# A change to a kernel

A Trainium2 kernel in Tile for eight cores. Each change is traced through the code before it is run; then its result is given, and at the end why.

## The inputs

From the reference program:

~~~python
kernel_name = 'mk_prb_d2_jaxref_r8_f9c1cd'
~~~

The reference program's inputs, by name, type and shape, before any split over the cores:

~~~text
L0_attn_x: bfloat16 [32, 256, 128]
L0_attn_Wq: bfloat16 [128, 128]
L0_attn_bq: bfloat16 [128]
L0_attn_Wdown: bfloat16 [128, 32]
L0_attn_bdown: bfloat16 [32]
L0_attn_Wup: bfloat16 [32, 256]
L0_attn_bup: bfloat16 [256]
L0_attn_Wout: bfloat16 [128, 128]
L0_attn_bout: bfloat16 [128]
L0_ffn_W_gate: bfloat16 [128, 8]
L0_ffn_W_in: bfloat16 [8, 128, 512]
L0_ffn_b_in: bfloat16 [8, 512]
L0_ffn_W_out: bfloat16 [8, 512, 128]
L0_ffn_b_out: bfloat16 [8, 128]
L1_attn_W_in: bfloat16 [128, 384]
L1_attn_b_in: bfloat16 [384]
L1_attn_k0: bfloat16 [1, 128, 128]
L1_attn_k1: bfloat16 [1, 128, 128]
L1_attn_gamma: bfloat16 [128]
L1_attn_beta: bfloat16 [128]
L1_attn_W_out: bfloat16 [128, 128]
L1_attn_b_out: bfloat16 [128]
L1_ffn_gate_w: bfloat16 [8, 128]
L1_ffn_w1: bfloat16 [8, 128, 512]
L1_ffn_b1: bfloat16 [8, 512]
L1_ffn_w2: bfloat16 [8, 512, 128]
L1_ffn_b2: bfloat16 [8, 128]
~~~

## The kernel

This version passes the check below.

~~~python
from contextlib import ExitStack
import ml_dtypes
import numpy as np
import concourse.bass as bass
import concourse.tile as tile
from concourse import mybir
F32 = mybir.dt.float32
BF = mybir.dt.bfloat16
ACT = mybir.ActivationFunctionType
ALU = mybir.AluOpType
AX = mybir.AxisListType
P = 128
NT = 8
NE = 8
EPS = 1e-5
def input_shard_spec():
    return {"L0_attn_x": (("core_a", "core_b", "hbm"), None, None)}
def _dft_tables():
    n = 512
    t = np.arange(256)[:, None].astype(np.float64)
    f = np.arange(256)[None, :].astype(np.float64)
    ang = 2 * np.pi * t * f / n
    alt = (-1.0) ** np.arange(256)
    fa = np.cos(ang)
    fb = -np.sin(ang)
    fb[:, 0] = alt
    fwd = np.concatenate([fa, fb], axis=1)
    ia = 2.0 / n * np.cos(ang)
    ia[:, 0] = 1.0 / n
    ib = -2.0 / n * np.sin(ang)
    ib[:, 0] = alt / n
    inv = np.concatenate([ia, ib], axis=1).T
    fwd2 = fwd.reshape(128, 2, 512)
    fwdk = fwd[:128].reshape(128, 1, 512)
    inv2 = inv.reshape(4, 128, 128, 2).transpose(1, 0, 3, 2)
    return (
        np.concatenate([fwd2.reshape(128, -1), fwdk.reshape(128, -1), inv2.reshape(128, -1)], axis=1)
        .astype(ml_dtypes.bfloat16)
    )
def kernel(tc: tile.TileContext, ins: dict, outs: list) -> None:
    nc = tc.nc
    dft_d = nc.inline_tensor(_dft_tables(), name="dfttab")
    hs_np = np.zeros((P, 16), np.float32)
    hs_np[np.arange(P), np.arange(P) // 8] = 1.0
    cst_d = nc.inline_tensor(np.concatenate([np.eye(P), hs_np], axis=1).astype(ml_dtypes.bfloat16), name="csttab")
    kd = nc.dram_tensor("kd", [2, P, 512], BF)
    with ExitStack() as ctx:
        const = ctx.enter_context(tc.tile_pool(name="const", bufs=1))
        work = ctx.enter_context(tc.tile_pool(name="work", bufs=2))
        big = ctx.enter_context(tc.tile_pool(name="big", bufs=1))
        hpool = ctx.enter_context(tc.tile_pool(name="hp", bufs=3))
        pup = ctx.enter_context(tc.tile_pool(name="pup", bufs=3, space=bass.MemoryType.PSUM))
        pdn = ctx.enter_context(tc.tile_pool(name="pdn", bufs=2, space=bass.MemoryType.PSUM))
        pms = ctx.enter_context(tc.tile_pool(name="pms", bufs=3, space=bass.MemoryType.PSUM))
        x_sb = const.tile([P, NT, P], BF, name="x_sb")
        xr = ins["L0_attn_x"][:, :, :].rearrange("b (p k) d -> p b (k d)", k=2)
        xsv = x_sb[:].rearrange("p (b k) d -> p b (k d)", k=2)
        nc.sync.dma_start(out=xsv[:, 0:2], in_=xr[:, 0:2])
        cst = const.tile([P, P + 16], BF, name="cst")
        nc.scalar.dma_start(out=cst[:], in_=cst_d[:, :])
        identb = cst[:, 0:P]
        hsum = cst[:, P:P + 16]
        wg0 = const.tile([P, NE], BF, name="wg0")
        wq = const.tile([P, P], BF, name="wq")
        wdn = const.tile([P, 32], BF, name="wdn")
        wup = const.tile([32, 256], BF, name="wup")
        wout = const.tile([P, P], BF, name="wout")
        win0 = const.tile([P, NE, 512], BF, tag="w0a", name="win0")
        wou0 = const.tile([P, NE, 4, P], BF, tag="w0b", name="wou0")
        win1 = const.tile([P, NE, 512], BF, name="win1")
        wou1 = const.tile([P, NE, 4, P], BF, name="wou1")
        def load_experts(eng, lo, hi, win, wou, wi_d, wo_d):
            eng.dma_start(out=win[:, lo:hi], in_=wi_d[lo:hi].rearrange("e d m -> d e m"))
            eng.dma_start(
                out=wou[:, lo:hi].rearrange("p e c d -> p e (c d)"),
                in_=wo_d[lo:hi].rearrange("e (p c) d -> p e (c d)", c=4),
            )
        brw = const.tile([16, 512], BF, name="brw")
        NR = 13
        rows = const.tile([NR, P], BF, name="rows")
        nc.vector.memset(rows[:], 0.0)
        nc.scalar.dma_start(out=brw[0:8], in_=ins["L0_ffn_b_in"][:, :])
        load_experts(nc.scalar, 0, 1, win0, wou0, ins["L0_ffn_W_in"], ins["L0_ffn_W_out"])
        nc.sync.dma_start(out=wdn[:], in_=ins["L0_attn_Wdown"][:, :])
        nc.sync.dma_start(out=wup[:], in_=ins["L0_attn_Wup"][:, :])
        nc.sync.dma_start(out=rows[12:13, 0:32], in_=ins["L0_attn_bdown"][None, :])
        nc.sync.dma_start(out=rows[8:9], in_=ins["L0_attn_bq"][None, :])
        nc.sync.dma_start(out=wq[:], in_=ins["L0_attn_Wq"][:, :])
        nc.sync.dma_start(out=wg0[:], in_=ins["L0_ffn_W_gate"][:, :])
        nc.sync.dma_start(out=xsv[:, 2:4], in_=xr[:, 2:4])
        nc.scalar.dma_start(out=brw[8:16], in_=ins["L1_ffn_b1"][:, :])
        nc.scalar.dma_start(out=rows[0:8], in_=ins["L1_ffn_gate_w"][:, :])
        nc.scalar.dma_start(out=rows[10:11], in_=ins["L1_attn_gamma"][None, :])
        nc.scalar.dma_start(out=rows[11:12], in_=ins["L1_attn_beta"][None, :])
        bvr = const.tile([1, 256], BF, name="bvr")
        nc.sync.dma_start(out=bvr[:], in_=ins["L0_attn_bup"][None, :])
        load_experts(nc.sync, 1, 2, win0, wou0, ins["L0_ffn_W_in"], ins["L0_ffn_W_out"])
        for e in (2, 4, 6):
            load_experts(nc.sync, e, e + 2, win0, wou0, ins["L0_ffn_W_in"], ins["L0_ffn_W_out"])
        nc.sync.dma_start(out=wout[:], in_=ins["L0_attn_Wout"][:, :])
        bo0 = const.tile([9, P], BF, name="bo0")
        nc.sync.dma_start(out=bo0[0:8], in_=ins["L0_ffn_b_out"][:, :])
        nc.sync.dma_start(out=bo0[8:9], in_=ins["L0_attn_bout"][None, :])
        def late_loads():
            nc.sync.dma_start(out=bo1[0:8], in_=ins["L1_ffn_b2"][:, :])
            nc.sync.dma_start(out=bo1[8:9], in_=ins["L1_attn_b_out"][None, :])
            nc.sync.dma_start(out=kk[:, 0], in_=ins["L1_attn_k0"][0])
            nc.sync.dma_start(out=kk[:, 1], in_=ins["L1_attn_k1"][0])
            nc.sync.dma_start(out=wi1[:], in_=ins["L1_attn_W_in"][:, :])
            nc.sync.dma_start(out=bi1[:], in_=ins["L1_attn_b_in"][None, :])
            nc.sync.dma_start(out=wo1[:], in_=ins["L1_attn_W_out"][:, :])
            nc.sync.dma_start(out=dft[:], in_=dft_d[:, :])
            for q in range(4):
                load_experts(nc.sync, 2 * q, 2 * q + 2, win1, wou1, ins["L1_ffn_w1"], ins["L1_ffn_w2"])
        bo1 = const.tile([9, P], BF, name="bo1")
        kk = const.tile([P, 2, P], BF, name="kk")
        wi1 = const.tile([P, 384], BF, name="wi1")
        bi1 = const.tile([1, 384], BF, name="bi1")
        wo1 = const.tile([P, P], BF, name="wo1")
        dft = const.tile([P, 2560], BF, name="dft")
        fwd = dft[:, 0:1024].rearrange("p (k f) -> p k f", k=2)
        fwdk = dft[:, 1024:1536]
        inv = dft[:, 1536:2560].rearrange("p (m k t) -> p m k t", m=4, k=2)
        identf = const.tile([P, P], F32, name="identf_s")
        nc.vector.tensor_copy(identf[:], identb)
        ones = const.tile([1, P], BF, name="ones")
        nc.vector.memset(ones[:], 1.0)
        negh = const.tile([P, NT], F32, name="negh")
        nc.gpsimd.memset(negh[:], -0.5)
        def psm(shape, dt=F32):
            return pms.tile(shape, dt, tag="ms", name="ms")
        def rstd(var_ap, n, tag):
            r = work.tile([P, n], F32, tag="rstd" + tag, name="rstd")
            ve = work.tile([P, n], F32, tag="ve" + tag, name="ve")
            nc.vector.tensor_scalar(ve[:], var_ap, EPS, None, ALU.add)
            nc.gpsimd.tensor_tensor(r[:], ve[:], negh[:, 0:n], ALU.pow)
            return r
        def layernorm(src, tag):
            st = work.tile([P, 4, 6], F32, tag="st" + tag, name="st")
            mv = work.tile([P, 4, 2], F32, tag="mv" + tag, name="mv")
            for t in range(4):
                nc.vector.bn_stats(st[:, t], src[:, t])
                nc.vector.bn_aggr(mv[:, t], st[:, t])
            r = rstd(mv[:, :, 1], 4, tag)
            xn = big.tile([P, 4, P], F32, tag="xn" + tag, name="xn", bufs=2)
            for t in range(4):
                nc.vector.tensor_scalar(xn[:, t], src[:, t], mv[:, t, 0:1], r[:, t:t + 1], ALU.subtract, ALU.mult)
            return xn, mv, r
        def transpose_hilo(xn, tag):
            pt = psm([P, 4, P])
            for t in range(4):
                nc.tensor.transpose(pt[:, t], xn[:, t], identf[:])
            hi = big.tile([P, 4 * P], BF, tag="hi" + tag, name="hi", bufs=2)
            lo = big.tile([P, 4 * P], BF, tag="lo" + tag, name="lo", bufs=2)
            nc.scalar.copy(hi[:], pt[:].rearrange("p a b -> p (a b)"))
            nc.vector.tensor_tensor(lo[:], pt[:].rearrange("p a b -> p (a b)"), hi[:], ALU.subtract)
            return hi, lo
        def gate(hi, lo, wg, tag):
            pl = psm([P, 4, NE])
            for t in range(4):
                sl = slice(t * P, (t + 1) * P)
                nc.tensor.matmul(pl[:, t], hi[:, sl], wg, start=True, stop=False)
                nc.tensor.matmul(pl[:, t], lo[:, sl], wg, start=False, stop=True)
            lg = work.tile([P, 4, NE], F32, tag="lg" + tag, name="lg")
            nc.vector.tensor_copy(lg[:], pl[:])
            m8 = work.tile([P, 4, 8], F32, tag="m8" + tag, name="m8")
            for t in range(4):
                nc.vector.max(m8[:, t], lg[:, t])
            df = work.tile([P, 4], F32, tag="df" + tag, name="df")
            nc.vector.tensor_tensor(df[:], m8[:, :, 0], m8[:, :, 1], ALU.subtract)
            th = work.tile([P, 4], F32, tag="th" + tag, name="th")
            nc.scalar.activation(th[:], df[:], ACT.Tanh, scale=0.5)
            w2 = work.tile([P, 4], F32, tag="w2" + tag, name="w2")
            nc.vector.tensor_scalar(w2[:], th[:], -0.5, 0.5, ALU.mult, ALU.add)
            eq = work.tile([P, 4, NE], F32, tag="eq" + tag, name="eq")
            ge = work.tile([P, 4, NE], F32, tag="ge" + tag, name="ge")
            b8 = lambda ap: ap.unsqueeze(2).to_broadcast([P, 4, NE])
            nc.vector.tensor_tensor(eq[:], lg[:], b8(m8[:, :, 0]), ALU.is_equal)
            nc.vector.tensor_tensor(ge[:], lg[:], b8(m8[:, :, 1]), ALU.is_ge)
            nc.vector.tensor_tensor(eq[:], eq[:], b8(th[:]), ALU.mult)
            nc.vector.tensor_tensor(ge[:], ge[:], b8(w2[:]), ALU.mult)
            c = work.tile([P, 4, 9], F32, tag="c" + tag, name="c")
            nc.vector.memset(c[:, :, 8:9], 1.0)
            nc.vector.tensor_tensor(c[:, :, 0:8], eq[:], ge[:], ALU.add)
            pc = psm([9, 4, P])
            for t in range(4):
                nc.tensor.transpose(pc[:, t], c[:, t], identf[:])
            cT = work.tile([9, 4 * P], BF, tag="cT" + tag, name="cT")
            nc.scalar.copy(cT[:], pc[:].rearrange("p a b -> p (a b)"))
            return c, cT
        def moe(hi, c, win, wou, layer, base, last=None, extra=None):
            acc = base
            for e in range(NE):
                h = hpool.tile([P, 4, 512], BF, tag="h", name="h")
                wv = win[:, e].rearrange("d (m c) -> d c m", c=4)
                for ch in range(4):
                    pu = pup.tile([P, 512], F32, tag="up", name="pu")
                    nc.tensor.matmul(pu[:], wv[:, ch], hi[:], start=True, stop=True)
                    nc.scalar.activation(h[:, ch], pu[:], ACT.Gelu, bias=bcol[:, ch, 8 * layer + e:8 * layer + e + 1])
                py = pdn.tile([P, 4, P], F32, tag="dn", name="py")
                for t in range(4):
                    for ch in range(4):
                        nc.tensor.matmul(py[:, t], h[:, ch, t * P:(t + 1) * P], wou[:, e, ch], start=(ch == 0), stop=(ch == 3))
                if last is not None and e == NE - 1:
                    pre = big.tile([P, 4, P], F32, tag="pre", name="pre")
                    nc.vector.tensor_tensor(pre[:], acc[:], extra[:], ALU.add)
                    acc = pre
                    for t in range(4):
                        nc.vector.scalar_tensor_tensor(last[:, t], py[:, t], c[:, t, e:e + 1], acc[:, t], ALU.mult, ALU.add)
                    return None
                z = work.tile([P, 4, P], BF, tag="z", name="z", bufs=3)
                nc.vector.tensor_tensor(z[:], py[:], c[:, :, e:e + 1].to_broadcast([P, 4, P]), ALU.mult)
                nacc = big.tile([P, 4, P], F32, tag="acc", name="acc", bufs=4)
                nc.gpsimd.tensor_tensor(nacc[:], acc if e == 0 else acc[:], z[:], ALU.add)
                acc = nacc
            return acc
        pbc = psm([P, 4, 16], BF)
        bcol = const.tile([P, 4, 16], F32, name="bcol")
        bv4 = brw[:].rearrange("e (m c) -> e c m", c=4)
        for ch in range(4):
            nc.tensor.transpose(pbc[:, ch], bv4[:, ch], identb[0:16, 0:16])
        nc.vector.tensor_copy(bcol[:], pbc[:])
        pr = psm([P, NR], BF)
        nc.tensor.transpose(pr[:, 0:NR], rows[:], identb[0:NR, 0:NR])
        cols = const.tile([P, NR], F32, name="cols")
        nc.vector.tensor_copy(cols[:], pr[:])
        wg1 = const.tile([P, NE], BF, name="wg1")
        nc.vector.tensor_copy(wg1[:], pr[:, 0:8])
        beta_b = const.tile([P, 1], BF, name="beta_b")
        nc.vector.tensor_copy(beta_b[:], pr[:, 11:12])
        kbias = const.tile([P, 1], F32, name="kbias")
        wupk = const.tile([32, P], BF, name="wupk")
        wupv = const.tile([32, P], BF, name="wupv")
        bvp = const.tile([1, P], BF, name="bvp")
        bkp = const.tile([1, P], BF, name="bkp")
        nc.vector.tensor_copy(bkp[:].rearrange("l (d h) -> l d h", d=8), bvr[:].rearrange("l (h two d) -> l two d h", two=2, d=8)[:, 0])
        nc.vector.tensor_copy(wupk[:].rearrange("l (d h) -> l d h", d=8), wup[:].rearrange("l (h two d) -> l two d h", two=2, d=8)[:, 0])
        nc.vector.tensor_copy(wupv[:].rearrange("l (d h) -> l d h", d=8), wup[:].rearrange("l (h two d) -> l two d h", two=2, d=8)[:, 1])
        nc.vector.tensor_copy(bvp[:].rearrange("l (d h) -> l d h", d=8), bvr[:].rearrange("l (h two d) -> l two d h", two=2, d=8)[:, 1])
        pkb = psm([P, 1])
        nc.tensor.matmul(pkb[:], bkp[:], ones[:, 0:1], start=True, stop=True)
        nc.vector.tensor_copy(kbias[:], pkb[:])
        L0 = []
        for hf in range(2):
            xh = x_sb[:, 4 * hf:4 * hf + 4]
            xn, mv, r = layernorm(xh, "a")
            hi, lo = transpose_hilo(xn, "a")
            c, cT = gate(hi, lo, wg0[:], "a")
            pl = psm([32, 512])
            nc.tensor.matmul(pl[:], wdn[:], hi[:], start=True, stop=True)
            latT = work.tile([32, 512], BF, tag="latT", name="latT")
            nc.scalar.activation(latT[:], pl[:], ACT.Identity, bias=cols[0:32, 12:13])
            pk = psm([P, 512])
            nc.tensor.matmul(pk[:], wupk[:], latT[:], start=True, stop=True)
            kT = work.tile([P, 512], BF, tag="kT", name="kT")
            nc.scalar.activation(kT[:], pk[:], ACT.Identity, bias=kbias[:])
            nc.sync.dma_start(out=kd[hf], in_=kT[:])
            ks = []
            for g in range(0, 16, 4):
                kg = big.tile([P, 4, 512], BF, tag="ks", name="ks", bufs=5)
                ks.append(kg)
                base = kd[hf, g:g + 4]
                src = bass.AP(base.tensor, base.offset, [[0, 16], [16 * 512, 8], [1, 4 * 512]])
                nc.sync.dma_start(out=kg[:].rearrange("p g t -> p (g t)"), in_=src)
            pq = psm([P, 512])
            nc.tensor.matmul(pq[:], wq[:], hi[:], start=True, stop=True)
            qT = work.tile([P, 512], BF, tag="qT", name="qT")
            nc.scalar.activation(qT[:], pq[:], ACT.Identity, bias=cols[:, 8:9])
            pv = psm([P, 4, P])
            for t in range(4):
                nc.tensor.matmul(pv[:, t], latT[:, t * P:(t + 1) * P], wupv[:], start=True, stop=False)
                nc.tensor.matmul(pv[:, t], ones[:], bvp[:], start=False, stop=True)
            vt = work.tile([P, 4, P], BF, tag="vt", name="vt")
            nc.scalar.copy(vt[:], pv[:])
            for kg in ks:
                nc.vector.tensor_tensor(kg[:], kg[:], qT[:].unsqueeze(1).to_broadcast([P, 4, 512]), ALU.mult)
            sc = work.tile([P, 4, 16, 16], F32, tag="sc", name="sc", bufs=1)
            for t2 in range(2):
                ps = psm([P, 2, 16, 16])
                for tt in range(2):
                    t = 2 * t2 + tt
                    for g in range(16):
                        nc.tensor.matmul(ps[:, tt, g], ks[g // 4][:, g % 4, t * P:(t + 1) * P], hsum, start=True, stop=True)
                psv = ps[:].rearrange("p t g h -> p t h g")
                mx = work.tile([P, 2, 16], F32, tag="mx", name="mx")
                nc.vector.tensor_reduce(mx[:], psv, AX.X, ALU.max)
                nc.vector.tensor_tensor(sc[:, 2 * t2:2 * t2 + 2], psv, mx[:].unsqueeze(3).to_broadcast([P, 2, 16, 16]), ALU.subtract)
            ex = work.tile([P, 4, 16, 16], BF, tag="ex", name="ex")
            nc.scalar.activation(ex[:], sc[:], ACT.Exp, scale=float(1.0 / np.sqrt(8.0)))
            sm = work.tile([P, 4, 16], F32, tag="sm", name="sm")
            nc.vector.tensor_reduce(sm[:], ex[:], AX.X, ALU.add)
            rc = work.tile([P, 4, 16], F32, tag="rc", name="rc")
            nc.vector.reciprocal(rc[:], sm[:])
            t4 = work.tile([P, 4, P, 4], BF, tag="t4", name="t4", bufs=1)
            for t in range(4):
                pd = big.tile([P, 16, 8, 16], BF, tag="pd", name="pd", bufs=2)
                nc.vector.tensor_tensor(
                    pd[:],
                    ex[:, t].unsqueeze(2).to_broadcast([P, 16, 8, 16]),
                    vt[:, t].rearrange("p (d g) -> p d g", g=16).unsqueeze(1).to_broadcast([P, 16, 8, 16]),
                    ALU.mult,
                )
                pf = pd[:].rearrange("p h d g -> p (h d) g")
                t8 = work.tile([P, P, 8], BF, tag="t8", name="t8")
                nc.vector.tensor_tensor(t8[:], pf[:, :, 0:8], pf[:, :, 8:16], ALU.add)
                nc.vector.tensor_tensor(t4[:, t], t8[:, :, 0:4], t8[:, :, 4:8], ALU.add)
            t4 = t4[:].rearrange("p t c g -> p (t c) g")
            t2_ = work.tile([P, 512, 2], BF, tag="t2", name="t2", bufs=1)
            nc.vector.tensor_tensor(t2_[:], t4[:, :, 0:2], t4[:, :, 2:4], ALU.add)
            t1_ = work.tile([P, 512], F32, tag="t1", name="t1", bufs=1)
            nc.vector.tensor_tensor(t1_[:], t2_[:, :, 0], t2_[:, :, 1], ALU.add)
            ob = work.tile([P, 4, P], BF, tag="ob", name="ob")
            nc.vector.tensor_tensor(
                ob[:].rearrange("p t (h d) -> p (t h) d", d=8),
                t1_[:].rearrange("p (a d) -> p a d", d=8),
                rc[:].rearrange("p t h -> p (t h)").unsqueeze(2).to_broadcast([P, 64, 8]),
                ALU.mult,
            )
            po = psm([P, 4, P], BF)
            for t in range(4):
                nc.tensor.transpose(po[:, t], ob[:, t], identb)
            oT = work.tile([P, 512], BF, tag="oT", name="oT")
            nc.scalar.copy(oT[:], po[:].rearrange("p a b -> p (a b)"))
            pa = psm([P, 4, P])
            for t in range(4):
                sl = slice(t * P, (t + 1) * P)
                nc.tensor.matmul(pa[:, t], cT[:, sl], bo0[:], start=True, stop=False)
                nc.tensor.matmul(pa[:, t], oT[:, sl], wout[:], start=False, stop=True)
            att_o = big.tile([P, 4, P], F32, tag="att_o", name="att_o", bufs=2)
            nc.scalar.copy(att_o[:], pa[:])
            acc = moe(hi, c, win0, wou0, 0, xh)
            x1 = big.tile([P, 4, P], F32, tag="x1", name="x1", bufs=2)
            nc.vector.tensor_tensor(x1[:], att_o[:], acc[:], ALU.add)
            L0.append(x1)
            if hf == 0:
                late_loads()
        wig = const.tile([P, 384], BF, name="wig")
        nc.vector.tensor_scalar(wig[:], wi1[:], cols[:, 10:11], None, ALU.mult)
        pb = psm([1, 384])
        nc.tensor.matmul(pb[:], beta_b[:], wi1[:], start=True, stop=True)
        brow = const.tile([1, 384], BF, name="brow")
        nc.vector.tensor_tensor(brow[:], pb[:], bi1[:], ALU.add)
        pbb = psm([P, 384])
        nc.tensor.matmul(pbb[:], ones[:], brow[:], start=True, stop=True)
        bb = const.tile([P, 384], F32, name="bb")
        nc.scalar.copy(bb[:], pbb[:])
        CT = const.tile([P, 2, 4, 2, P], BF, name="CT")
        for i in range(2):
            pk = psm([P, P], BF)
            nc.tensor.transpose(pk[:], kk[:, i], identb)
            kT_ = work.tile([P, P], BF, tag="kTt", name="kTt")
            nc.scalar.copy(kT_[:], pk[:])
            pf = psm([P, 4, P])
            for m in range(4):
                nc.tensor.matmul(pf[:, m], fwdk[:, m * P:(m + 1) * P], kT_[:], start=True, stop=True)
            nc.scalar.copy(CT[:, i, 0], pf[:, 0:2])
            nc.scalar.copy(CT[:, i, 3], pf[:, 0:2])
            nc.scalar.copy(CT[:, i, 2], pf[:, 2:4])
            nc.vector.tensor_scalar(CT[:, i, 1], pf[:, 2:4], -1.0, None, ALU.mult)
            nc.vector.tensor_copy(CT[0:1, i, 3, 0], pf[0:1, 2])
            nc.vector.memset(CT[0:1, i, 1, 0], 0.0)
            nc.vector.memset(CT[0:1, i, 2, 0], 0.0)
        def conv(src, i):
            ab = work.tile([P, 4, 256], BF, tag="cab", name="cab")
            for m2 in range(2):
                pf = psm([P, 2, 256])
                for mm in range(2):
                    m = 2 * m2 + mm
                    for k in range(2):
                        nc.tensor.matmul(pf[:, mm], fwd[:, k, m * P:(m + 1) * P], src[:, k], start=(k == 0), stop=(k == 1))
                nc.scalar.copy(ab[:, 2 * m2:2 * m2 + 2], pf[:])
            y = work.tile([P, 4, 256], BF, tag="cy", name="cy")
            t1 = work.tile([P, 2, 256], BF, tag="ct1", name="ct1")
            v4 = lambda ap: ap.rearrange("p k (b d) -> p k b d", b=2)
            cb = lambda j: CT[:, i, j].unsqueeze(2).to_broadcast([P, 2, 2, P])
            for o, (ja, jb) in enumerate(((0, 1), (2, 3))):
                yo = y[:, 2 * o:2 * o + 2]
                nc.vector.tensor_tensor(v4(yo), v4(ab[:, 0:2]), cb(ja), ALU.mult)
                nc.vector.tensor_tensor(v4(t1[:]), v4(ab[:, 2:4]), cb(jb), ALU.mult)
                nc.vector.tensor_tensor(yo, yo, t1[:], ALU.add)
            po = psm([P, 2, 256])
            for k in range(2):
                for m in range(4):
                    nc.tensor.matmul(po[:, k], inv[:, m, k], y[:, m], start=(m == 0), stop=(m == 3))
            return po
        every = [const.tile([P, 8, 512], BF, tag="w0" + "ab"[i], name="every%d" % i) for i in range(2)]
        mine = const.tile([P, 2, 4, P], BF, name="mine")
        ov = outs[0][:, :, :].rearrange("(r b) (p k) d -> p r b (k d)", r=8, k=2)
        coll = tc.collective(replica_groups=[list(range(8))], shared_outs=[every[0][:], every[1][:]], sems=2)
        cc = coll.__enter__()
        for hf in range(2):
            x1 = L0[hf]
            xn, mv, r1 = layernorm(x1, "b")
            hi, lo = transpose_hilo(xn, "b")
            c, cT = gate(hi, lo, wg1[:], "b")
            v2 = work.tile([P, 4], F32, tag="v2", name="v2")
            nc.vector.tensor_tensor(v2[:], r1[:], r1[:], ALU.mult)
            nc.vector.tensor_tensor(v2[:], v2[:], mv[:, :, 1], ALU.mult)
            r2 = rstd(v2[:], 4, "b2")
            pj = big.tile([P, 3, 2, 2, P], BF, tag="pj", name="pj")
            for t in range(4):
                pp = psm([P, 384])
                nc.tensor.matmul(pp[:], hi[:, t * P:(t + 1) * P], wig[:], start=True, stop=True)
                nc.vector.scalar_tensor_tensor(pj[:, :, t % 2, t // 2], pp[:].rearrange("p (w d) -> p w d", w=3), r2[:, t:t + 1], bb[:].rearrange("p (w d) -> p w d", w=3), ALU.mult, ALU.add)
            f2 = lambda w: pj[:, w].rearrange("p k b d -> p k (b d)")
            y1 = conv(f2(0), 0)
            z1 = work.tile([P, 2, 256], BF, tag="z1", name="z1")
            nc.vector.tensor_tensor(z1[:], y1[:], f2(1), ALU.mult)
            y2 = conv(z1[:], 1)
            z2 = work.tile([P, 2, 256], BF, tag="z2", name="z2")
            nc.vector.tensor_tensor(z2[:], y2[:], f2(2), ALU.mult)
            pz = psm([P, 4, P], BF)
            for t in range(4):
                nc.tensor.transpose(pz[:, t], z2[:, t % 2, (t // 2) * P:(t // 2 + 1) * P], identb)
            zT = work.tile([P, 512], BF, tag="zT", name="zT")
            nc.scalar.copy(zT[:], pz[:].rearrange("p a b -> p (a b)"))
            pa = psm([P, 4, P])
            for t in range(4):
                sl = slice(t * P, (t + 1) * P)
                nc.tensor.matmul(pa[:, t], cT[:, sl], bo1[:], start=True, stop=False)
                nc.tensor.matmul(pa[:, t], zT[:, sl], wo1[:], start=False, stop=True)
            xs = big.tile([P, 4, P], F32, tag="xs", name="xs")
            nc.gpsimd.tensor_tensor(xs[:], x1[:], xn[:], ALU.add)
            accB = big.tile([P, 4, P], F32, tag="accB", name="accB")
            nc.scalar.copy(accB[:], pa[:])
            moe(hi, c, win1, wou1, 1, xs[:], last=mine[:, hf], extra=accB)
            cc.remote_dma_broadcast_einops(every[hf][:], mine[:, hf].rearrange("p t d -> p (t d)"), remote_sem=cc.sems[hf], repeat="R p f -> S p R f")
            cc.wait_inc(cc.sems[hf], 16, acquire=[every[hf][:]])
            for b in range(2):
                for r2_ in range(2):
                    eng = nc.sync if r2_ else nc.scalar
                    eng.dma_start(out=ov[:, 4 * r2_:4 * r2_ + 4, 2 * hf + b], in_=every[hf][:, 4 * r2_:4 * r2_ + 4].rearrange("p r (b f) -> p r b f", b=2)[:, :, b])
        coll.__exit__(None, None, None)
~~~

## The check

Each version is built for the chip and then run in the instruction-level simulator with its race detector on. The run must end, and the outputs must be finite and agree with the reference within bounds. A version can fail by a data race, a semaphore race, a deadlock, NaN or inf, wrong values, a read of memory that it has not written, or a refusal by the build. The simulator fills memory that was never written with NaN and refuses most reads of bytes that still belong to an earlier tile. Tile gives a tile its slot at its first write; tiles of one tag take their slots in the order in which the code first writes them, while other ready work may be reordered; a deadlock over slots is found when the kernel is built.

## Change 1, to the kernel above

~~~diff
--- before.py
+++ after.py
@@ -81,13 +81,13 @@
         nc.vector.memset(rows[:], 0.0)
         nc.scalar.dma_start(out=brw[0:8], in_=ins["L0_ffn_b_in"][:, :])
         load_experts(nc.scalar, 0, 1, win0, wou0, ins["L0_ffn_W_in"], ins["L0_ffn_W_out"])
+        nc.sync.dma_start(out=xsv[:, 2:4], in_=xr[:, 2:4])
         nc.sync.dma_start(out=wdn[:], in_=ins["L0_attn_Wdown"][:, :])
         nc.sync.dma_start(out=wup[:], in_=ins["L0_attn_Wup"][:, :])
         nc.sync.dma_start(out=rows[12:13, 0:32], in_=ins["L0_attn_bdown"][None, :])
         nc.sync.dma_start(out=rows[8:9], in_=ins["L0_attn_bq"][None, :])
         nc.sync.dma_start(out=wq[:], in_=ins["L0_attn_Wq"][:, :])
         nc.sync.dma_start(out=wg0[:], in_=ins["L0_ffn_W_gate"][:, :])
-        nc.sync.dma_start(out=xsv[:, 2:4], in_=xr[:, 2:4])
         nc.scalar.dma_start(out=brw[8:16], in_=ins["L1_ffn_b1"][:, :])
         nc.scalar.dma_start(out=rows[0:8], in_=ins["L1_ffn_gate_w"][:, :])
         nc.scalar.dma_start(out=rows[10:11], in_=ins["L1_attn_gamma"][None, :])
@@ -188,32 +188,29 @@
             cT = work.tile([9, 4 * P], BF, tag="cT" + tag, name="cT")
             nc.scalar.copy(cT[:], pc[:].rearrange("p a b -> p (a b)"))
             return c, cT
-        def moe(hi, c, win, wou, layer, base, last=None, extra=None):
-            acc = base
-            for e in range(NE):
-                h = hpool.tile([P, 4, 512], BF, tag="h", name="h")
-                wv = win[:, e].rearrange("d (m c) -> d c m", c=4)
+        def expert(st, e, win, wou, layer):
+            hi, c = st["hi"], st["c"]
+            h = hpool.tile([P, 4, 512], BF, tag="h", name="h")
+            wv = win[:, e].rearrange("d (m c) -> d c m", c=4)
+            for ch in range(4):
+                pu = pup.tile([P, 512], F32, tag="up", name="pu")
+                nc.tensor.matmul(pu[:], wv[:, ch], hi[:], start=True, stop=True)
+                nc.scalar.activation(h[:, ch], pu[:], ACT.Gelu, bias=bcol[:, ch, 8 * layer + e:8 * layer + e + 1])
+            py = pdn.tile([P, 4, P], F32, tag="dn", name="py")
+            for t in range(4):
                 for ch in range(4):
-                    pu = pup.tile([P, 512], F32, tag="up", name="pu")
-                    nc.tensor.matmul(pu[:], wv[:, ch], hi[:], start=True, stop=True)
-                    nc.scalar.activation(h[:, ch], pu[:], ACT.Gelu, bias=bcol[:, ch, 8 * layer + e:8 * layer + e + 1])
-                py = pdn.tile([P, 4, P], F32, tag="dn", name="py")
+                    nc.tensor.matmul(py[:, t], h[:, ch, t * P:(t + 1) * P], wou[:, e, ch], start=(ch == 0), stop=(ch == 3))
+            if layer == 1 and e == NE - 1:
+                pre = big.tile([P, 4, P], F32, tag="pre", name="pre")
+                nc.vector.tensor_tensor(pre[:], st["acc"], st["att"][:], ALU.add)
                 for t in range(4):
-                    for ch in range(4):
-                        nc.tensor.matmul(py[:, t], h[:, ch, t * P:(t + 1) * P], wou[:, e, ch], start=(ch == 0), stop=(ch == 3))
-                if last is not None and e == NE - 1:
-                    pre = big.tile([P, 4, P], F32, tag="pre", name="pre")
-                    nc.vector.tensor_tensor(pre[:], acc[:], extra[:], ALU.add)
-                    acc = pre
-                    for t in range(4):
-                        nc.vector.scalar_tensor_tensor(last[:, t], py[:, t], c[:, t, e:e + 1], acc[:, t], ALU.mult, ALU.add)
-                    return None
-                z = work.tile([P, 4, P], BF, tag="z", name="z", bufs=3)
-                nc.vector.tensor_tensor(z[:], py[:], c[:, :, e:e + 1].to_broadcast([P, 4, P]), ALU.mult)
-                nacc = big.tile([P, 4, P], F32, tag="acc", name="acc", bufs=4)
-                nc.gpsimd.tensor_tensor(nacc[:], acc if e == 0 else acc[:], z[:], ALU.add)
-                acc = nacc
-            return acc
+                    nc.vector.scalar_tensor_tensor(st["out"][:, t], py[:, t], c[:, t, e:e + 1], pre[:, t], ALU.mult, ALU.add)
+                return
+            z = work.tile([P, 4, P], BF, tag="z", name="z", bufs=3)
+            nc.vector.tensor_tensor(z[:], py[:], c[:, :, e:e + 1].to_broadcast([P, 4, P]), ALU.mult)
+            nacc = big.tile([P, 4, P], F32, tag="acc", name="acc", bufs=4)
+            nc.gpsimd.tensor_tensor(nacc[:], st["acc"], z[:], ALU.add)
+            st["acc"] = nacc[:]
         pbc = psm([P, 4, 16], BF)
         bcol = const.tile([P, 4, 16], F32, name="bcol")
         bv4 = brw[:].rearrange("e (m c) -> e c m", c=4)
@@ -240,12 +237,18 @@
         pkb = psm([P, 1])
         nc.tensor.matmul(pkb[:], bkp[:], ones[:, 0:1], start=True, stop=True)
         nc.vector.tensor_copy(kbias[:], pkb[:])
-        L0 = []
-        for hf in range(2):
+        S0 = [dict(), dict()]
+        S1 = [dict(), dict()]
+        def ln0(hf):
             xh = x_sb[:, 4 * hf:4 * hf + 4]
             xn, mv, r = layernorm(xh, "a")
             hi, lo = transpose_hilo(xn, "a")
-            c, cT = gate(hi, lo, wg0[:], "a")
+            S0[hf].update(xh=xh, hi=hi, lo=lo, acc=xh)
+        def gate0(hf):
+            st = S0[hf]
+            st["c"], st["cT"] = gate(st["hi"], st["lo"], wg0[:], "a")
+        def proj_k(hf):
+            hi = S0[hf]["hi"]
             pl = psm([32, 512])
             nc.tensor.matmul(pl[:], wdn[:], hi[:], start=True, stop=True)
             latT = work.tile([32, 512], BF, tag="latT", name="latT")
@@ -262,6 +265,9 @@
                 base = kd[hf, g:g + 4]
                 src = bass.AP(base.tensor, base.offset, [[0, 16], [16 * 512, 8], [1, 4 * 512]])
                 nc.sync.dma_start(out=kg[:].rearrange("p g t -> p (g t)"), in_=src)
+            S0[hf].update(ks=ks, latT=latT)
+        def proj_qv(hf):
+            hi, latT = S0[hf]["hi"], S0[hf]["latT"]
             pq = psm([P, 512])
             nc.tensor.matmul(pq[:], wq[:], hi[:], start=True, stop=True)
             qT = work.tile([P, 512], BF, tag="qT", name="qT")
@@ -272,6 +278,9 @@
                 nc.tensor.matmul(pv[:, t], ones[:], bvp[:], start=False, stop=True)
             vt = work.tile([P, 4, P], BF, tag="vt", name="vt")
             nc.scalar.copy(vt[:], pv[:])
+            S0[hf].update(qT=qT, vt=vt)
+        def scores(hf):
+            ks, qT = S0[hf]["ks"], S0[hf]["qT"]
             for kg in ks:
                 nc.vector.tensor_tensor(kg[:], kg[:], qT[:].unsqueeze(1).to_broadcast([P, 4, 512]), ALU.mult)
             sc = work.tile([P, 4, 16, 16], F32, tag="sc", name="sc", bufs=1)
@@ -291,6 +300,9 @@
             nc.vector.tensor_reduce(sm[:], ex[:], AX.X, ALU.add)
             rc = work.tile([P, 4, 16], F32, tag="rc", name="rc")
             nc.vector.reciprocal(rc[:], sm[:])
+            S0[hf].update(ex=ex, rc=rc)
+        def attend(hf):
+            ex, rc, vt, cT = (S0[hf][k] for k in ("ex", "rc", "vt", "cT"))
             t4 = work.tile([P, 4, P, 4], BF, tag="t4", name="t4", bufs=1)
             for t in range(4):
                 pd = big.tile([P, 16, 8, 16], BF, tag="pd", name="pd", bufs=2)
@@ -328,38 +340,44 @@
                 nc.tensor.matmul(pa[:, t], oT[:, sl], wout[:], start=False, stop=True)
             att_o = big.tile([P, 4, P], F32, tag="att_o", name="att_o", bufs=2)
             nc.scalar.copy(att_o[:], pa[:])
-            acc = moe(hi, c, win0, wou0, 0, xh)
+            S0[hf]["att"] = att_o
+        def finish0(hf):
             x1 = big.tile([P, 4, P], F32, tag="x1", name="x1", bufs=2)
-            nc.vector.tensor_tensor(x1[:], att_o[:], acc[:], ALU.add)
-            L0.append(x1)
-            if hf == 0:
-                late_loads()
+            nc.vector.tensor_tensor(x1[:], S0[hf]["att"][:], S0[hf]["acc"], ALU.add)
+            S1[hf]["x1"] = x1
+        def moe0(hf, lo, hi):
+            for e in range(lo, hi):
+                expert(S0[hf], e, win0, wou0, 0)
+        def moe1(hf, lo, hi):
+            for e in range(lo, hi):
+                expert(S1[hf], e, win1, wou1, 1)
         wig = const.tile([P, 384], BF, name="wig")
-        nc.vector.tensor_scalar(wig[:], wi1[:], cols[:, 10:11], None, ALU.mult)
-        pb = psm([1, 384])
-        nc.tensor.matmul(pb[:], beta_b[:], wi1[:], start=True, stop=True)
         brow = const.tile([1, 384], BF, name="brow")
-        nc.vector.tensor_tensor(brow[:], pb[:], bi1[:], ALU.add)
-        pbb = psm([P, 384])
-        nc.tensor.matmul(pbb[:], ones[:], brow[:], start=True, stop=True)
         bb = const.tile([P, 384], F32, name="bb")
-        nc.scalar.copy(bb[:], pbb[:])
         CT = const.tile([P, 2, 4, 2, P], BF, name="CT")
-        for i in range(2):
-            pk = psm([P, P], BF)
-            nc.tensor.transpose(pk[:], kk[:, i], identb)
-            kT_ = work.tile([P, P], BF, tag="kTt", name="kTt")
-            nc.scalar.copy(kT_[:], pk[:])
-            pf = psm([P, 4, P])
-            for m in range(4):
-                nc.tensor.matmul(pf[:, m], fwdk[:, m * P:(m + 1) * P], kT_[:], start=True, stop=True)
-            nc.scalar.copy(CT[:, i, 0], pf[:, 0:2])
-            nc.scalar.copy(CT[:, i, 3], pf[:, 0:2])
-            nc.scalar.copy(CT[:, i, 2], pf[:, 2:4])
-            nc.vector.tensor_scalar(CT[:, i, 1], pf[:, 2:4], -1.0, None, ALU.mult)
-            nc.vector.tensor_copy(CT[0:1, i, 3, 0], pf[0:1, 2])
-            nc.vector.memset(CT[0:1, i, 1, 0], 0.0)
-            nc.vector.memset(CT[0:1, i, 2, 0], 0.0)
+        def setup1():
+            nc.vector.tensor_scalar(wig[:], wi1[:], cols[:, 10:11], None, ALU.mult)
+            pb = psm([1, 384])
+            nc.tensor.matmul(pb[:], beta_b[:], wi1[:], start=True, stop=True)
+            nc.vector.tensor_tensor(brow[:], pb[:], bi1[:], ALU.add)
+            pbb = psm([P, 384])
+            nc.tensor.matmul(pbb[:], ones[:], brow[:], start=True, stop=True)
+            nc.scalar.copy(bb[:], pbb[:])
+            for i in range(2):
+                pk = psm([P, P], BF)
+                nc.tensor.transpose(pk[:], kk[:, i], identb)
+                kT_ = work.tile([P, P], BF, tag="kTt", name="kTt")
+                nc.scalar.copy(kT_[:], pk[:])
+                pf = psm([P, 4, P])
+                for m in range(4):
+                    nc.tensor.matmul(pf[:, m], fwdk[:, m * P:(m + 1) * P], kT_[:], start=True, stop=True)
+                nc.scalar.copy(CT[:, i, 0], pf[:, 0:2])
+                nc.scalar.copy(CT[:, i, 3], pf[:, 0:2])
+                nc.scalar.copy(CT[:, i, 2], pf[:, 2:4])
+                nc.vector.tensor_scalar(CT[:, i, 1], pf[:, 2:4], -1.0, None, ALU.mult)
+                nc.vector.tensor_copy(CT[0:1, i, 3, 0], pf[0:1, 2])
+                nc.vector.memset(CT[0:1, i, 1, 0], 0.0)
+                nc.vector.memset(CT[0:1, i, 2, 0], 0.0)
         def conv(src, i):
             ab = work.tile([P, 4, 256], BF, tag="cab", name="cab")
             for m2 in range(2):
@@ -386,13 +404,22 @@
         every = [const.tile([P, 8, 512], BF, tag="w0" + "ab"[i], name="every%d" % i) for i in range(2)]
         mine = const.tile([P, 2, 4, P], BF, name="mine")
         ov = outs[0][:, :, :].rearrange("(r b) (p k) d -> p r b (k d)", r=8, k=2)
+        S1[0]["out"], S1[1]["out"] = mine[:, 0], mine[:, 1]
         coll = tc.collective(replica_groups=[list(range(8))], shared_outs=[every[0][:], every[1][:]], sems=2)
         cc = coll.__enter__()
-        for hf in range(2):
-            x1 = L0[hf]
+        def ln1(hf):
+            x1 = S1[hf]["x1"]
             xn, mv, r1 = layernorm(x1, "b")
             hi, lo = transpose_hilo(xn, "b")
-            c, cT = gate(hi, lo, wg1[:], "b")
+            S1[hf].update(hi=hi, lo=lo, mv=mv, r1=r1)
+            xs = big.tile([P, 4, P], F32, tag="xs", name="xs", bufs=2)
+            nc.gpsimd.tensor_tensor(xs[:], x1[:], xn[:], ALU.add)
+            S1[hf]["acc"] = xs[:]
+        def gate1(hf):
+            st = S1[hf]
+            st["c"], st["cT"] = gate(st["hi"], st["lo"], wg1[:], "b")
+        def proj1(hf):
+            hi, mv, r1 = (S1[hf][k] for k in ("hi", "mv", "r1"))
             v2 = work.tile([P, 4], F32, tag="v2", name="v2")
             nc.vector.tensor_tensor(v2[:], r1[:], r1[:], ALU.mult)
             nc.vector.tensor_tensor(v2[:], v2[:], mv[:, :, 1], ALU.mult)
@@ -402,10 +429,16 @@
                 pp = psm([P, 384])
                 nc.tensor.matmul(pp[:], hi[:, t * P:(t + 1) * P], wig[:], start=True, stop=True)
                 nc.vector.scalar_tensor_tensor(pj[:, :, t % 2, t // 2], pp[:].rearrange("p (w d) -> p w d", w=3), r2[:, t:t + 1], bb[:].rearrange("p (w d) -> p w d", w=3), ALU.mult, ALU.add)
+            S1[hf]["pj"] = pj
+        def conv1(hf):
+            pj = S1[hf]["pj"]
             f2 = lambda w: pj[:, w].rearrange("p k b d -> p k (b d)")
             y1 = conv(f2(0), 0)
             z1 = work.tile([P, 2, 256], BF, tag="z1", name="z1")
             nc.vector.tensor_tensor(z1[:], y1[:], f2(1), ALU.mult)
+            S1[hf].update(z1=z1, f2=f2)
+        def conv2(hf):
+            z1, f2, cT = (S1[hf][k] for k in ("z1", "f2", "cT"))
             y2 = conv(z1[:], 1)
             z2 = work.tile([P, 2, 256], BF, tag="z2", name="z2")
             nc.vector.tensor_tensor(z2[:], y2[:], f2(2), ALU.mult)
@@ -419,15 +452,55 @@
                 sl = slice(t * P, (t + 1) * P)
                 nc.tensor.matmul(pa[:, t], cT[:, sl], bo1[:], start=True, stop=False)
                 nc.tensor.matmul(pa[:, t], zT[:, sl], wo1[:], start=False, stop=True)
-            xs = big.tile([P, 4, P], F32, tag="xs", name="xs")
-            nc.gpsimd.tensor_tensor(xs[:], x1[:], xn[:], ALU.add)
-            accB = big.tile([P, 4, P], F32, tag="accB", name="accB")
+            accB = big.tile([P, 4, P], F32, tag="accB", name="accB", bufs=2)
             nc.scalar.copy(accB[:], pa[:])
-            moe(hi, c, win1, wou1, 1, xs[:], last=mine[:, hf], extra=accB)
+            S1[hf]["att"] = accB
+        def emit(hf):
             cc.remote_dma_broadcast_einops(every[hf][:], mine[:, hf].rearrange("p t d -> p (t d)"), remote_sem=cc.sems[hf], repeat="R p f -> S p R f")
             cc.wait_inc(cc.sems[hf], 16, acquire=[every[hf][:]])
             for b in range(2):
                 for r2_ in range(2):
                     eng = nc.sync if r2_ else nc.scalar
                     eng.dma_start(out=ov[:, 4 * r2_:4 * r2_ + 4, 2 * hf + b], in_=every[hf][:, 4 * r2_:4 * r2_ + 4].rearrange("p r (b f) -> p r b f", b=2)[:, :, b])
+        ln0(0)
+        proj_k(0)
+        gate0(0)
+        moe0(0, 0, 1)
+        proj_qv(0)
+        ln0(1)
+        proj_k(1)
+        moe0(0, 1, 3)
+        gate0(1)
+        proj_qv(1)
+        moe0(0, 3, 4)
+        late_loads()
+        scores(0)
+        moe0(0, 4, 8)
+        attend(0)
+        moe0(1, 0, 3)
+        finish0(0)
+        scores(1)
+        setup1()
+        ln1(0)
+        gate1(0)
+        moe0(1, 3, 6)
+        attend(1)
+        proj1(0)
+        moe0(1, 6, 8)
+        finish0(1)
+        moe1(0, 0, 3)
+        ln1(1)
+        gate1(1)
+        conv1(0)
+        moe1(0, 3, 6)
+        proj1(1)
+        conv2(0)
+        moe1(0, 6, 8)
+        emit(0)
+        moe1(1, 0, 2)
+        conv1(1)
+        moe1(1, 2, 4)
+        conv2(1)
+        moe1(1, 4, 8)
+        emit(1)
         coll.__exit__(None, None, None)
~~~

### Trace

1. The hunks, in order.
- Loads: the DMA `xsv[:, 2:4]` moves ahead of `wdn`, still on sync.
- `moe` becomes `expert(st, e, ...)`: same tags `h`, `up`, `dn`, `z`, `acc`, `pre`; state passes through `st`.
- Layer 0's loop body becomes `ln0`, `gate0`, `proj_k`, `proj_qv`, `scores`, `attend`, `finish0`, with dictionaries `S0` and `S1`.
- `setup1()` wraps the `wig`/`bb`/`CT` work.
- `coll.__enter__()` now stands in the code before all layer-0 work; `every` shares tags `w0a`/`w0b` with `win0`/`wou0`.
- Layer 1 becomes `ln1`, `gate1`, `proj1`, `conv1`, `conv2`, `emit`; `xs` and `accB` get `bufs=2`.
- A schedule interleaves the two halves.

2. Loads. Layernorm of half 1 reads `x_sb[:, 4:8]`, which is `xsv[:, 2:4]`. The same DMA writes those bytes, only earlier. Closed.

3. `expert`. `st["acc"]` starts as `xh` (layer 0) or `xs[:]` (layer 1), then becomes `nacc[:]`. For layer 1, e=7, `pre` takes `st["acc"]` plus `st["att"]`, and `st["out"]` is `mine[:, hf]`. `S1[0]["out"], S1[1]["out"] = mine[:, 0], mine[:, 1]` is set before the calls. `S1[hf]["att"]` is set by `conv2(hf)`, called before `moe1(0, 6, 8)` and `moe1(1, 4, 8)`. Names close.

4. Tag `acc`, four slots. `moe0(0,...)` writes tiles 0 to 7 and tile 7 lives until `finish0(0)`. `moe0(1, 0, 3)` writes 8, 9, 10 before that call. Slots 0, 1, 2 are free once their successors were summed, so tile 7 may keep slot 3. `finish0(0)` needs `att` from `attend(0)` and tile 7, neither behind tile 11. Later chains run one after another: 11 to 15, then `moe1(0)` 16 to 22, then `moe1(1)`. No cycle.

5. Space. Only `xs` and `accB` grow, by 2048 B each.
- const: about 57408 B, including four expert tables of 8192.
- work: about 62144 B.
- big: xn 8192, hi and lo 8192, pre 2048, acc 8192, ks 20480, pd 8192, att_o 4096, x1 4096, pj 3072, xs 4096, accB 4096, together 74752 B.
- hp: 12288 B.
The total is 206592 B. The Trainium skill's page on SBUF gives about 208 KiB usable, so about 6,200 B remain. PSUM stays at 3 + 2 + 3 = 8 banks.

6. Tag `ks`, five slots. `proj_k(0)` takes four; `proj_k(1)` takes the fifth and then needs the slot of `ks[0]` of half 0, last read by the matmuls of `scores(0)`, which stand later in the code. Does `scores(0)` need anything behind those DMAs? Its `ks` of half 0 are loaded, `qT` comes from `proj_qv(0)`, and the `ms` tiles ahead of it (`gate0(1)`, `proj_qv(1)`) read `hi`, `latT` and weights, not `ks` of half 1. The blocked `kg` tiles hold no PSUM bank. The wait resolves; it is a wait on later code, not a cycle.

7. `every` behind `win0`. The slot frees after `moe0(1, 6, 8)`, which stands after `__enter__` in the code. What `__enter__` issues is not printed, so nothing is concluded about it. The layer-0 experts themselves read only `win0`, `wou0`, `hi`, `c`, `bcol`.

8. Layer-0 half tiles: `hia`, `xna`, `latT`, `kT`, `qT`, `vt`, `ca`, `cTa`, `ex`, `rc`, `att_o`, `x1` have two slots and two tiles each. `sc`, `t4`, `t2`, `t1` have one slot; their second tile is first written in `scores(1)` or `attend(1)`, after `scores(0)` and `attend(0)` have consumed the first. Closed.

9. Layer-1 half tiles. `hib`, `lob`, `cb`, `cTb`, `rstdb`, `mvb`, `xs`, `accB`, `z1` have two slots. `pj` remains `big.tile([P, 3, 2, 2, P], BF, tag="pj", name="pj")` in a pool with `bufs=1`: one slot. The schedule reads:
`proj1(0)` ... `conv1(0)`, `moe1(0, 3, 6)`, `proj1(1)`, `conv2(0)`.
Half 0's `pj` is read in `conv1(0)` as `f2(0)`, `f2(1)`, and in `conv2(0)` by `nc.vector.tensor_tensor(z2[:], y2[:], f2(2), ALU.mult)`. So `pj` of half 1, first written in `proj1(1)`, must wait for `conv2(0)`, which stands after it. In the earlier version each half finished with `pj` before the next began.

10. Is that wait resolvable by reordering, as in step 6? In `proj1(1)`, for t = 0 to 3, `pp = psm([P, 384])` is written by a matmul, then read by `nc.vector.scalar_tensor_tensor(pj[:, :, t % 2, t // 2], pp[:]...)`. The matmuls need only `hi` and `wig`, so pp0, pp1, pp2 can take the three `ms` slots. Their only reader is the write into `pj`, which has no slot. pp0 therefore cannot be released, and pp3 cannot get a slot.

11. What does `conv2(0)` need? `conv(z1[:], 1)` starts with `pf = psm([P, 2, 256])`, also tag `ms`. Its first write comes after pp0 to pp3 in the order of the tag, so it needs pp3 to have had a slot. Then two `pf` and one `po` must pass before `z2` reads `f2(2)`. The chain is:
- pj(1) waits for the `z2` multiply of half 0;
- that multiply waits for `po` of `conv2(0)`;
- `po` and the `pf` before it wait behind pp3 for an `ms` slot;
- pp3 waits for pp0's release;
- pp0's release waits for the write into pj(1).
It is closed on itself.

12. Could another bank break it? `pms` has `bufs=3`; `pup` and `pdn` are separate pools. With three slots and four `pp` tiles ahead, even one freed slot does not help, since every `pp` reader writes the same slotless `pj`. Other ready work such as `moe1(0, 3, 6)` frees no `ms` bank and no `pj`.

13. Remaining places. `conv1(0)` precedes `proj1(1)`, so it finishes. `setup1` runs after `late_loads` and before `proj1(0)`, so `wig` and `bb` are written in time. `emit(hf)` follows the write of `mine[:, hf]`; its lines are unchanged.

14. Weighing. The cycle of steps 9 to 11 uses only the slot counts and the code's order of first writes, and holds on every schedule. It is met when slots are assigned, before any value is computed. The collective's early entry (step 7) stays undecided and ranks below. The forecast is a deadlock over the `pj` and `ms` slots, found at build.

Verdict before the run: it deadlocks (chance of passing: 4 in 100).

### Result

The version deadlocked.

~~~text
concourse.bass_interp.DeadlockException: Deadlock detected!
Tile pj_1662 (needed by I-1665, InstTensorScalarPtr from kernel.py::431) is waiting for a slot of tag 'pj' (without tag= or offset=, a tile's tag is its name) of pool 'big' (bufs=1); all of that tag's slots are held by pj_1268.
Tile ms_1672 (needed by I-1673, InstMatmult from kernel.py::430) is waiting for a slot of tag 'ms' (without tag= or offset=, a tile's tag is its name) of pool 'pms' (bufs=3); all of that tag's slots are held by ms_1663, ms_1666, ms_1669.
If the tiles on a line above must be live at the same time, raise bufs= for their tag or give some of them another tag.
Core 0, ins I-1674, InstTensorScalarPtr from kernel.py::431 deadlocked waiting for instruction I-1673, InstMatmult from kernel.py::430 to complete in instruction I-1674
Core 0, ins I-1677, InstMatmult from kernel.py::388 deadlocked waiting for instruction I-1673, InstMatmult from kernel.py::430 to start in instruction I-1677
Core 0, ins I-1678, InstMatmult from kernel.py::388 deadlocked waiting for instruction I-1673, InstMatmult from kernel.py::430 to start in instruction I-1678
Core 0, ins I-1678, InstMatmult from kernel.py::388 deadlocked waiting for instruction I-1677, InstMatmult from kernel.py::388 to start in instruction I-1678
Core 0, ins I-1679, InstMatmult from kernel.py::388 deadlocked waiting for instruction I-1678, InstMatmult from kernel.py::388 to start in instruction I-1679
Core 0, ins I-1681, InstTensorCopy from kernel.py::389 deadlocked waiting for instruction I-1680, InstMatmult from /o
~~~

## Trying a fix

Steps 9 to 11 found this. pj_1662, wanted by I-1665, is half 1's tile and pj_1268 half 0's; ms_1663, ms_1666, ms_1669 are pp0 to pp2, and ms_1672 is pp3. The message is cut later. Half 1 needs its own pj slot, which keeps the schedule.

~~~diff
--- before.py
+++ after.py
@@ -425,5 +425,5 @@
             nc.vector.tensor_tensor(v2[:], v2[:], mv[:, :, 1], ALU.mult)
             r2 = rstd(v2[:], 4, "b2")
-            pj = big.tile([P, 3, 2, 2, P], BF, tag="pj", name="pj")
+            pj = big.tile([P, 3, 2, 2, P], BF, tag="pj", name="pj", bufs=2)
             for t in range(4):
                 pp = psm([P, 384])
~~~

Only two pj tiles are made, so two slots let each pp be read and released before conv2(0) needs its banks. The extra 3072 B fit the about 6,200 B left in step 5. Apart from `ks` (step 6) and `every` (step 7), the other half-1 tiles already have two slots or a finished predecessor. The message names no waiting every tile. What remains is an unseen fault in the early collective entry or in the layer-1 tail, which weighs little. Chance of passing: 87 in 100.

The patched version passed the check.

The run confirms that a second slot for `pj` ends the deadlock and that the space suffices. The early `__enter__` and the layer-1 tail also passed the check. It shows nothing of other schedules, and the patched version was not run on a chip. The patch cures the fault for the check: it adds no order, keeps the whole interleaving and gives up only 3072 B per partition. Calling `proj1(1)` after `conv2(0)` would also end this cycle, but it would give up that part of the interleaving.

## Why change 1 failed

The deciding rule is the given one: a tile takes its slot at its first write, and the tiles of one tag are first written in code order. A wait on a later read resolves only if that read needs nothing behind the waiting write.

Before the change the same one-slot line was safe, because the loop finished each half's `f2(2)` before the next half wrote its `pj`.

On a chip. The build stops while the instructions are being ordered, so no program exists and nothing reaches a chip.

The trace in hindsight. The forecast was right, and steps 9 to 11 decided it.

Two statements are too narrow, without changing a conclusion. Step 7 says the layer-0 experts "read only `win0`, `wou0`, `hi`, `c`, `bcol`"; they also read `st["acc"]`, and their own `pu`, `h`, `py` and `z`. Step 6 says the intervening `ms` tiles "read `hi`, `latT` and weights"; `gate0(1)` also reads `lo` and `c`, though no `ks` of half 1.

Step 7 left the unprinted body of `__enter__` undecided; the patched version keeps that placement and passes, so it does not stop this check. The patched version also keeps step 6's five `ks` slots.

To carry over. When a loop over halves is split into interleaved stages, check for each tag, whatever its `bufs=`, whether a tile's first write now stands before the last read of the tile whose slot it must take. If it does, check whether tiles of another tag, such as PSUM tiles drained only into it, block that last read.
